# A change to a kernel

A Trainium2 kernel in raw Bass. Each change is traced through the code before it is run; then its result is given, and at the end why.

## The inputs

From the reference program:

~~~python
kernel_name = 'mk_flamingo_gated_d1_seqx_r4_503bc7'
~~~

The reference program's inputs, by name, type and shape:

~~~text
x: float32 [16, 256, 256]
ctx_1024: float32 [16, 120, 256]
g_xattn: float32 [1]
g_ffn: float32 [1]
L0_xattn_fm_w: float32 [16, 16]
L0_xattn_fm_b: float32 [16]
L0_xattn_fc_w: float32 [256, 512]
L0_xattn_fc_b: float32 [256]
L0_ffn_gate_query: float32 [16, 256]
L0_ffn_log_temp: float32 []
L0_ffn_w1: float32 [16, 256, 1024]
L0_ffn_b1: float32 [16, 1024]
L0_ffn_w2: float32 [16, 1024, 256]
L0_ffn_b2: float32 [16, 256]
~~~

## The kernel

This version passes the check below. Parts that the changes do not touch are left out, as marked.

~~~python
from contextlib import ExitStack
import numpy as np
import concourse.bass as bass
from concourse import mybir
F32 = mybir.dt.float32
F32R = mybir.dt.float32r
I32 = mybir.dt.int32
U32 = mybir.dt.uint32
ALU = mybir.AluOpType
ACT = mybir.ActivationFunctionType
AX = mybir.AxisListType.X
P = 128
B, N, D = 16, 256, 256
KC = 120
HEADS, HD = 16, 16
EXP = 2 * HD
HG = P // EXP
G = HEADS // HG
T = N // P
KD = D // P
E, FF = 16, 1024
M = FF // P
CAP = int(512 * 2.0 / E)
# ... lines 24 to 27 left out
class Arena:
    def __init__(self, nc, start, end):
        self.nc, self.at, self.end = nc, start, end
    def take(self, name, shape, dt=F32):
        size = 4 * int(np.prod(shape[1:]))
        size += -size % 32
        assert self.at + size <= self.end, (name, self.at + size, self.end)
        tensor = self.nc.alloc_sbuf_tensor_at(name, shape, dt, offset=self.at)
        self.at += size
        return tensor
# ... lines 38 to 44 left out
RAW = 4
# ... lines 46 to 61 left out
        at, count = ROUND_AT[n], IN_ROUND[n]
# ... lines 63 to 94 left out
    at, left = ROUND_AT[-1], M * RAW - ROUND_AT[-1]
# ... lines 96 to 106 left out
    at = M * e + m
# ... lines 108 to 118 left out
    at = 4 * (i - SINKHORN_AT) + c - 1
    return (at // 2, at % 2) if 0 <= at < 2 * SINKHORN else (None, None)
def uses(order, kinds):
    table = {}
    for i in ITERATIONS:
        for step, part, offset, c in order:
            n, phase = sinkhorn(i, c)
            if step in ("to_n", "to_e"):
                if phase == ("to_e", "to_n").index(step) and (n > 0 or phase == 1):
                    table[step, 0, n] = len(table)
            elif 0 <= i + offset < B:
                table[step, part, i + offset] = len(table)
    for step, part, b in window_steps():
        if step in kinds and (step not in ("fc", "logits") or in_a(b, part) == (order is A_ORDER)):
            table[step, part, b] = len(table)
    return table
# ... lines 135 to 139 left out
def attention_and_routing(nc, dram, keep, dying, live, arena):
    with ExitStack() as ctx:
        sb = arena.take
        def sb2(name, shape, dt=F32):
            return [arena.take(f"{name}{h}", shape, dt) for h in range(2)]
        def ps(name):
            return ctx.enter_context(nc.psum_tensor(name, [P, 512], F32))
        def sem(name):
            return ctx.enter_context(nc.semaphore(name))
        ident, logits = keep["ident"], keep["logits"]
# ... lines 150 to 174 left out
        router_w = sb("router_w", [P, KD, E])
        neg_half = sb("neg_half", [P, T])
        eps = sb("eps", [P, T])
        x_in = [dying.take(f"x_in{r}", [P, T, D]) for r in range(NX)]
        ctx_in = [dying.take(f"ctx_in{r}", [KC, D]) for r in range(NX)]
        xn = dying.take("xn", [P, T, D])
        xcT = dying.take("xcT", [P, KD, N + KC])
        xc_hi = dying.take("xc_hi", [P, KD, N + KC], F32R)
        xc_lo = dying.take("xc_lo", [P, KD, N + KC], F32R)
        feat = [dying.take(f"feat{r}", [P, G, N + KC]) for r in range(NF)]
        probT = [dying.take(f"probT{h}", [KC, HG, 2 * N]) for h in range(2)]
        v = [dying.take(f"v{p}", [KC, G * P]) for p in range(2)]
        max_rows = [dying.take(f"max_rows{p}", [P, N], F32R) for p in range(2)]
        x_bias = [live.take(f"x_bias{r}", [P, T, D]) for r in range(NB)]
        attn_raw = [live.take(f"attn_raw{p}", [P, G, N]) for p in range(2)]
        attnT = [live.take(f"attnT{p}", [P, G, N]) for p in range(2)]
        x1_out = [live.take(f"x1_out{p}", [P, T, D]) for p in range(2)]
# ... lines 192 to 204 left out
        x2T = sb("x2T", [P, KD * P])
# ... lines 206 to 226 left out
        tanh_f, slot_row, consts, b1 = (keep[n] for n in ("tanh_f", "slot_row", "consts", "b1"))
        w_in, w_hi, w_lo, stash = (keep[n] for n in ("w_in", "w_hi", "w_lo", "stash"))
        x_rows, x_hi, x_lo = (keep[n] for n in ("x_rows", "x_hi", "x_lo"))
# ... lines 230 to 262 left out
        xT_ps = score_ps[0]
# ... lines 264 to 282 left out
        e_max, e_shift, e_exp, e_sum, e_log, e_done = (per_half("e_" + n) for n in ("max", "shift", "exp", "sum", "log", "done"))
# ... lines 284 to 290 left out
        rows_in = [sem(f"rows_in{p}") for p in range(2)]
# ... lines 292 to 301 left out
        def wide(small):
# ... lines 303 to 318 left out
        def _(sp):
# ... lines 320 to 348 left out
            def load_w1(u):
# ... lines 350 to 352 left out
                sp.dma_start(w1_part(m).rearrange("p (k f) -> p k f", k=KD),
                             dram["w1"][u // M * D:u // M * D + D, m * P:m * P + P].rearrange("(k p) f -> p k f", p=P)
                             ).then_inc(w1_in[m], 16)
            def load_w0(m):
# ... lines 357 to 361 left out
                sp.dma_start(w0_rows[r][:, 0:D].rearrange("p (k f) -> p k f", k=KD),
# ... lines 363 to 415 left out
        def _(pool):
            pool.memset(ident[:, :], 0.0).then_inc(zeroed, 1)
            pool.wait_ge(zeroed, 1)
            pool.affine_select(out=ident[:, :], in_=ident[:, :], compare_op=ALU.not_equal, fill=1.0, base=0,
# ... lines 420 to 449 left out
            def split_max(b, t):
# ... lines 451 to 456 left out
                pool.tensor_tensor(max_parts[t][:, :, G:2 * G], neg_max[t][:, :, :], max_parts[t][:, :, 0:G],
                                   ALU.subtract).then_inc(max_split, 1)
# ... lines 459 to 469 left out
            def split_w1_lo(u):
                p, m = u // M % 2, u % M
                pool.wait_ge(w1_hi_done, u + 1)
                pool.tensor_tensor(w1_lo[p][:, m, :], w1_part(m), w1_hi[p][:, m, :].bitcast(F32), ALU.subtract
                                   ).then_inc(w1_done, 1)
            def split_w0_lo(m):
                pool.wait_ge(w0_hi_done, m + 1)
                pool.tensor_tensor(w_lo[0][:, m, :], w0_rows[m % 2][:, :], w_hi[0][:, m, :].bitcast(F32), ALU.subtract
                                   ).then_inc(w0_done, 1)
            def split_hidden(m):
                pool.wait_ge(h_hi_done, m + 1)
                pool.tensor_tensor(h_lo[m % 4], hidden[m % 2], h_hi[m % 4].bitcast(F32), ALU.subtract).then_inc(h_done_pool, 1)
            def fetch_late(n):
                e, h = VISITS[n]
                pool.wait_ge(rows_turned, KD * RAW)
# ... lines 485 to 487 left out
                for t in range(T * 2):
                    pool.indirect_dma_start(
                        out=x_rows[n][t][:, :], out_offset=None, in_=keep["x2_rows"],
                        in_offset=bass.IndirectOffsetOnAxis(ap=slot_row[:, e, 4 * h + t:4 * h + t + 1], axis=0)
                    ).then_inc(keep["rows_in"][n], 16)
            def fetch_rows(e):
# ... lines 494 to 497 left out
                if e >= 2:
                    pool.wait_ge(rows_turned, KD * (e - 1))
                for t in range(T * 2):
                    pool.indirect_dma_start(
                        out=x_rows[e % 2][t][:, :], out_offset=None, in_=keep["x2_rows"][0:HALF * N, :],
                        in_offset=bass.IndirectOffsetOnAxis(ap=slot_row[:, e, t:t + 1], axis=0)
                    ).then_inc(rows_in[e % 2], 16)
# ... lines 505 to 550 left out
        def _(act):
# ... lines 552 to 558 left out
            act.activation(block_hi[:, :, :], block_w[:, :, :], ACT.Copy).then_inc(block_hi_done, 1)
# ... lines 560 to 566 left out
            def take_max(b, t, before):
                act.wait_ge(a_filled, A_USE["maxT", t, b] + 1 + before)
                act.activation(max_rows[b % 2][:, t * P:t * P + P], bank_a[:, 0:P], ACT.Copy).then_inc(a_emptied, 1)
            def take_ctx(b):
                act.wait_ge(a_filled, A_USE["cT", 0, b] + 1)
                act.activation(xcT[:, :, N:], bank_a[:, P:P + KD * KC].rearrange("p (k c) -> p k c", k=KD), ACT.Copy
                               ).then_inc(a_emptied, 1)
            def take_x(b):
                act.wait_ge(v_filled, V_USE["xnT", 0, b] + 1)
                act.activation(xcT[:, :, 0:N], value_ps[:, :].rearrange("p (k n) -> p k n", k=KD), ACT.Copy
                               ).then_inc(v_emptied, 1)
            def round_inputs(b):
                act.wait_ge(a_emptied, A_USE["cT", 0, b] + 1)
                act.wait_ge(v_emptied, V_USE["xnT", 0, b] + 1)
                act.activation(xc_hi[:, :, :], xcT[:, :, :], ACT.Copy).then_inc(xc_hi_done, 1)
# ... lines 582 to 586 left out
            def take_keys(b):
                act.wait_ge(b_filled, B_USE["v", 0, b] + 1)
                act.activation(v[b % 2][:, :], bank_b[0:KC, :], ACT.Copy).then_inc(b_emptied, 1)
            def take_values(b, h):
# ... lines 591 to 593 left out
                act.activation(attn_raw[b % 2][:, 2 * h:2 * h + 2, :], value_ps[:, :].rearrange("p (g n) -> p g n", n=N),
                               ACT.Copy).then_inc(v_emptied, 1)
            def take_x2(b, t):
                act.wait_ge(v_filled, V_USE["x2T", t, b] + 1)
                act.activation(x2T[:, :], value_ps[:, 0:KD * P], ACT.Copy).then_inc(v_emptied, 1)
# ... lines 599 to 619 left out
            def split_w1_hi(u):
# ... lines 621 to 624 left out
                act.activation(w1_hi[p][:, m, :], w1_part(m), ACT.Copy).then_inc(w1_hi_done, 1)
            def split_w0_hi(m):
# ... lines 627 to 631 left out
                act.activation(w_hi[0][:, m, :], w0_rows[m % 2][:, :], ACT.Copy).then_inc(w0_hi_done, 1)
            def activate(m):
# ... lines 634 to 641 left out
                act.activation(hidden[m % 2], stash[0][:, m, :], ACT.Gelu_apprx_tanh, bias=consts[:, 0, m:m + 1]
                               ).then_inc(gelu_done, 1)
                act.wait_ge(gelu_done, m + 1)
                act.activation(h_hi[m % 4], hidden[m % 2], ACT.Copy).then_inc(h_hi_done, 1)
            def round_rows(e, k):
                act.wait_ge(rows_turned, KD * e + k + 1)
                act.activation(x_hi[e % 2][:, k, :], xT_ps[:, :], ACT.Copy).then_inc(rows_hi_done, 1)
            def keep_raw(e, m):
# ... lines 650 to 653 left out
                act.activation(stash[e][:, m, :], hidden_ps[m % 2][:, :], ACT.Copy).then_inc(raw_kept[m % 2], 1)
# ... lines 655 to 742 left out
        def _(pe):
            def key_max(b, c, g):
                t, f = c // 2, feat[b % NF]
                for i, j in enumerate(PAIRS[c % 2]):
                    rows = slice(EXP * j, EXP * j + EXP)
# ... lines 748 to 751 left out
            def score(b, q, half):
                g, f = 2 * (q // 2) + half, feat[b % NF]
                for i, j in enumerate(PAIRS[q % 2]):
                    rows = slice(EXP * j, EXP * j + EXP)
                    pe.matmul(score_ps[i][0:KC, half * N:half * N + N], f[rows, g, N:], f[rows, g, 0:N],
                              start=True, stop=False)
            def less_max(b, q, half):
                g = 2 * (q // 2) + half
                for i, j in enumerate(PAIRS[q % 2]):
                    rows = slice(EXP * j, EXP * j + EXP)
# ... lines 762 to 765 left out
            def turn_to_n(h, n):
                pe.wait_ge(e_done[h], n + 1)
                if h == 1:
                    dst = to_n_b
                elif ("to_n", 0, n) in A_USE:
                    dst = to_n_a[0]
                    pe.wait_ge(a_emptied, A_USE["to_n", 0, n])
                else:
                    dst = to_n_a[1]
                    pe.wait_ge(v_emptied, V_USE["to_n", 0, n])
                flat = over_e_out[h][:, :, :].rearrange("p q e -> p (q e)")
                for t in range(T):
                    ins = pe.transpose(dst[:, t * P:t * P + P], flat[:, t * P:t * P + P], ident[:, :])
# ... lines 779 to 784 left out
            def turn_to_e(h, n):
# ... lines 786 to 788 left out
                for t in range(T):
                    ins = pe.transpose(to_e_ps[h][:, t * P:t * P + P], over_n[h][:, t * P:t * P + P], ident[:, :])
# ... lines 791 to 794 left out
            def turn_slots(h):
                pe.wait_ge(listed[h], 2)
                for k, twice in enumerate((at_twice, top_twice)):
                    ins = pe.transpose(slot_ps[h][:, k * P:k * P + P], twice[h][:, :, :].rearrange("p a c -> p (a c)"),
                                       ident[:, :])
                ins.then_inc(slots_turned[h], 1)
            def turn_rows(e, k):
                if e == 0 and k == 0:
                    pe.wait_ge(exp_done, 2 * 4 * B)
                if k == 0:
                    if e == RAW:
                        pe.wait_ge(keep["rows_in"][0], 64)
                    else:
                        pe.wait_ge(rows_in[e % 2], 64 * (e // 2 + 1))
                pe.wait_ge(rows_done, KD * e + k)
                for t in range(2 * T):
                    ins = pe.transpose(xT_ps[:, t * P:t * P + P], x_rows[e % 2][t][:, k * P:k * P + P], ident[:, :])
                ins.then_inc(rows_turned, 1)
            def raw_step(e, m):
                u = M * e + m
                pe.wait_ge(w1_done, u + 1)
                if m == 0:
                    pe.wait_ge(rows_done, KD * e + KD)
# ... lines 818 to 821 left out
                for n, (d, w, x) in enumerate((d, w, x) for d in range(KD)
                                              for w, x in ((w1_hi, x_hi), (w1_hi, x_lo), (w1_lo, x_hi))):
                    ins = pe.matmul(hidden_ps[m % 2][:, :], w[e % 2][:, m, d * P:d * P + P], x[e % 2][:, d, :],
                                    start=(n == 0), stop=(n == 3 * KD - 1))
# ... lines 826 to 853 left out
            def turn_max(b, t):
                pe.wait_ge(a_emptied, A_USE["maxT", t, b])
                pe.wait_ge(max_split, T * b + t + 1)
                pe.transpose(bank_a[:, 0:P], max_parts[t][:, :, :].rearrange("p j e -> p (j e)"), ident[:, :]
                             ).then_inc(a_filled, 1)
            def turn_ctx(b, after):
                pe.wait_ge(a_emptied, A_USE["cT", 0, b] - after)
                pe.wait_ge(x_loaded[b % NX], 32 * (b // NX + 1))
                for k in range(KD):
                    ins = pe.transpose(bank_a[:, P + k * KC:P + k * KC + KC], ctx_in[b % NX][:, k * P:k * P + P],
                                       ident[0:KC, 0:KC])
                ins.then_inc(a_filled, 1)
            def turn_x(b):
                pe.wait_ge(v_emptied, V_USE["xnT", 0, b])
                pe.wait_ge(xn_done, b + 1)
                for k in range(KD):
                    for t in range(T):
                        ins = pe.transpose(value_ps[:, k * N + t * P:k * N + t * P + P], xn[:, t, k * P:k * P + P],
                                           ident[:, :])
# ... lines 873 to 883 left out
            def turn_keys(b):
# ... lines 885 to 887 left out
                for g in range(G):
                    ins = pe.transpose(bank_b[0:KC, g * P:g * P + P], feat[b % NF][:, g, N:], ident[:, :])
                ins.then_inc(b_filled, 1)
            def values(b, h):
# ... lines 892 to 894 left out
                for half in range(2):
                    g = 2 * h + half
                    for j in range(HG):
                        rows = slice(EXP * j, EXP * j + EXP)
# ... lines 899 to 901 left out
            def sums(b, h):
# ... lines 903 to 906 left out
                for half in range(2):
                    g = 2 * h + half
                    for t in range(T):
                        for j in range(HG):
                            rows = slice(EXP * j, EXP * j + EXP)
# ... lines 912 to 915 left out
            def logits_of(bank):
                for k in range(KD):
                    ins = pe.matmul(bank[:, D:D + E], x2T[:, k * P:k * P + P], router_w[:, k, :],
                                    start=(k == 0), stop=(k == KD - 1))
                return ins
            def project(b, t):
                bank, filled, emptied, use = rows_bank("fc", b, t)
# ... lines 923 to 925 left out
                if there(b - 1) and with_fc(b - 1):
                    pe.wait_ge(v_emptied, V_USE["x2T", t, b - 1] + 1)
                    logits_of(bank)
                pe.wait_ge(normed, 2 * b + 2)
                pe.wait_ge(weights_in, 2 * 16)
                for g in range(G):
                    ins = pe.matmul(bank[:, 0:D], attnT[b % 2][:, g, t * P:t * P + P], fc_w[:, g, :],
                                    start=(g == 0), stop=(g == G - 1))
                ins.then_inc(filled, 1)
            def turn_x2(b, t):
                pe.wait_ge(v_emptied, V_USE["x2T", t, b])
                pe.wait_ge(x2_done, T * b + t + 1)
                for k in range(KD):
                    ins = pe.transpose(value_ps[:, k * P:k * P + P], x2[t][:, k * P:k * P + P], ident[:, :])
                ins.then_inc(v_filled, 1)
            def route(b, t):
                bank, filled, emptied, use = rows_bank("logits", b, t)
                pe.wait_ge(emptied, use)
                pe.wait_ge(v_emptied, V_USE["x2T", t, b] + 1)
                logits_of(bank).then_inc(filled, 1)
# ... lines 946 to 957 left out
            def warm_up(n):
                for _ in range(n):
                    pe.matmul(sum_ps[:, 0:P], ident[:, :], ident[:, :], start=True, stop=True)
# ... lines 961 to 1018 left out
            for step, part, b in window_steps():
# ... lines 1020 to 1028 left out
                elif step == "turn":
                    turn_rows(part, b)
# ... lines 1031 to 1036 left out
                elif step == "warm":
                    for _ in range(part):
                        pe.matmul(score_ps[1][:, 0:P], ident[:, :], ident[:, :], start=True, stop=True)
# ... lines 1040 to 1050 left out
        def _(dve):
# ... lines 1052 to 1062 left out
            def norm_x(b):
# ... lines 1064 to 1066 left out
                for t in range(T):
                    ins = dve.tensor_scalar(xn[:, t, :], x_in[b % NX][:, t, :], mean_var1[:, t, 0:1], rstd1[:, t:t + 1],
                                            ALU.subtract, ALU.mult)
                ins.then_inc(xn_done, 1)
            def split_inputs(b):
                dve.wait_ge(xc_hi_done, b + 1)
                dve.tensor_tensor(xc_lo[:, :, :], xcT[:, :, :], xc_hi[:, :, :].bitcast(F32), ALU.subtract
# ... lines 1074 to 1087 left out
            def scale_logits(bank, b, t):
                return dve.tensor_scalar(logits[:, t, b, :], bank[:, D:D + E], inv_temp[:, 0:1], None, ALU.mult)
            def add_attention(b, t):
                n, p = T * b + t + 1, b % 2
                bank, filled, emptied, use = rows_bank("fc", b, t)
# ... lines 1093 to 1096 left out
                if there(b - 1) and with_fc(b - 1):
                    scale_logits(bank, b - 1, t)
                dve.scalar_tensor_tensor(x1_out[p][:, t, :], bank[:, 0:D], tanh_x[:, 0:1], x_bias[b % NB][:, t, :],
# ... lines 1100 to 1105 left out
            def norm_x2(b, t):
# ... lines 1107 to 1110 left out
                dve.tensor_scalar(x2[t][:, :], x1_out[b % 2][:, t, :], mean_var2[t][:, 0:1], rstd2[t][:, 0:1],
                                  ALU.subtract, ALU.mult).then_inc(x2_done, 1)
            def take_logits(b, t):
                bank, filled, emptied, use = rows_bank("logits", b, t)
                dve.wait_ge(filled, use + 1)
                scale_logits(bank, b, t).then_inc(emptied, 1)
# ... lines 1117 to 1140 left out
            blocks = [P, 2 * HG, 2, HD]
            dve.tensor_tensor(block_w[:, :, :].rearrange("p w (h s e) -> p (w h) s e", h=HG, s=2),
                              map_rows[:, :].rearrange("p (j s e) -> p j s e", j=1, s=1).to_broadcast(blocks),
                              block_mask[:, :].rearrange("p (j s e) -> p j s e", s=1, e=1).to_broadcast(blocks),
# ... lines 1145 to 1147 left out
            dve.tensor_tensor(block_lo[:, :, :], block_w[:, :, :], block_hi[:, :, :].bitcast(F32), ALU.subtract
# ... lines 1149 to 1155 left out
            def route_shift(h, n):
                if n == 0:
# ... lines 1158 to 1165 left out
                    for t in range(T):
                        ins = dve.tensor_tensor(
                            over_e[h][:, HALF * t:HALF * t + HALF, :], logits[:, t, HALF * h:HALF * h + HALF, :],
                            wide(over_e_max[h][:, :])[:, HALF * t:HALF * t + HALF, :], ALU.subtract)
                    ins.then_inc(e_shift[h], 1)
                else:
# ... lines 1172 to 1177 left out
                    ins = dve.tensor_tensor(over_e[h][:, :, :], groups(to_e_ps[h]), wide(over_e_max[h][:, :]), ALU.subtract)
# ... lines 1179 to 1185 left out
            def route_out(h, n):
                dve.wait_ge(e_log[h], n + 1)
                dve.tensor_tensor(over_e_out[h][:, :, :], over_e[h][:, :, :], wide(over_e_log[h][:, :]), ALU.subtract
# ... lines 1189 to 1192 left out
            def take_to_n(n):
                if ("to_n", 0, n) in A_USE:
                    dve.wait_ge(a_filled, A_USE["to_n", 0, n] + 1)
                    src, left = to_n_a[0], a_emptied
                else:
                    dve.wait_ge(v_filled, V_USE["to_n", 0, n] + 1)
                    src, left = to_n_a[1], v_emptied
                dve.tensor_reduce(neg_top[0][:, :], src, AX, ALU.max, negate=True)
                dve.tensor_copy(over_n_in[:, :], src).then_inc(left, 1)
            def route_norm(h, n):
                dve.wait_ge(n_log[h], n + 1)
                dve.tensor_scalar(over_n[h][:, :], to_n_b if h == 1 else over_n_in[:, :], neg_top[h][:, 0:1],
                                  over_n_log[h][:, 0:1], ALU.add, ALU.subtract).then_inc(n_done[h], 1)
            def top_round(h, r):
                eight = slice(8 * r, 8 * r + 8)
# ... lines 1208 to 1222 left out
            def keep_slots(h):
                dve.wait_ge(slots_turned[h], 1)
                for u in range(2):
                    half = slice(CAP * u, CAP * u + CAP)
                    for k in range(2):
                        src = slot_ps[h][half, k * P:k * P + P].rearrange("p (t q e) -> p q e t", q=2, e=E)[:, u, :, :]
                        if k == 0:
                            dve.tensor_copy(slot_row[half, :, 4 * h:4 * h + 4], src)
                        else:
                            ins = dve.tensor_scalar(consts[half, :, M + 4 * h:M + 4 * h + 4], src,
                                                    tanh_f[half, 0:1], None, ALU.mult)
                ins.then_inc(slots_kept[h], 1)
            def split_rows(e, k):
                dve.wait_ge(rows_hi_done, KD * e + k + 1)
                dve.tensor_tensor(x_lo[e % 2][:, k, :], xT_ps[:, :], x_hi[e % 2][:, k, :].bitcast(F32), ALU.subtract
                                  ).then_inc(rows_done, 1)
            def split_hidden(m):
                dve.wait_ge(h_hi_done, m + 1)
                dve.tensor_tensor(h_lo[m % 4], hidden[m % 2], h_hi[m % 4].bitcast(F32), ALU.subtract).then_inc(h_done_dve, 1)
# ... lines 1242 to 1247 left out
            def number_rows():
# ... lines 1249 to 1256 left out
                dve.tensor_copy(consts[:, :, 0:M], b1[:, :].rearrange("p (e m) -> p e m", m=M))
# ... lines 1258 to 1286 left out
                        add_attention(i - 2, 0)
                    if phase == 1:
                        route_norm(0, n)
                    for r in top_rounds(i, c):
                        top_round(0, r)
                    if i == 1 and c == 0:
                        number_rows()
                    if i == B - 1 and c == 2:
                        list_slots(0)
            keep_slots(0)
            for step, part, b in window_steps():
                if step == "fc":
                    add_attention(b, part)
                elif step == "x2":
                    norm_x2(b, part)
                elif step == "logits":
                    take_logits(b, part)
                elif step == "sums":
                    invert_sums(b)
                elif step == "normed":
                    dve.wait_ge(recip_in[b % 2], 16 * HG * (b // 2 + 1))
                    dve.wait_ge(v_emptied, V_USE["values", 1, b] + 1)
                    dve.wait_ge(b_filled, B_USE["fc", 1, b - 2] + 1)
                    dve.tensor_tensor(attnT[b % 2][:, 2:4, :], attn_raw[b % 2][:, 2:4, :], recip_rows[b % 2][:, 2:4, :],
                                      ALU.mult).then_inc(normed, 1)
                elif step == "turn":
                    split_rows(part, b)
                elif step == "keep" and not kept_by_act(part, b):
                    keep_raw(part, b)
                elif step == "affinity":
                    for r in range(CAP // 8):
                        top_round(1, r)
                    list_slots(1)
                elif step == "slots":
                    keep_slots(1)
                elif step == "activate" and b >= 4:
                    split_hidden(b)
                elif step == "shift":
                    route_shift(1, part)
                elif step == "sum":
                    route_sum(1, part)
                    route_out(1, part)
                elif step == "to_n":
                    route_neg_top(part)
                elif step == "norm":
                    route_norm(1, part)
TS = E * CAP // 2 // P
HS = TS * P
HELD = 4
LAST_TILES = (0, 2, 1, 3)
def expert_steps():
    def a(e, ms):
        return [(e, 0, m) for m in ms]
    def b(e, ms):
        return [(e, 1, m) for m in ms]
    def in_turn(first, second):
        return [step for pair in zip(first, second) for step in pair]
    early, late, every = range(M // 2), range(M // 2, M), range(M)
    order = b(0, early)
    for e in range(1, RAW):
        order += in_turn(b(e - 1, late), a(e, early)) + in_turn(b(e, early), a(e, late))
    order += b(RAW - 1, late)
    for e in range(RAW, E):
        order += a(e, every) + b(e, every)
    return order
ORDER = expert_steps()
AT = {step: q for q, step in enumerate(ORDER)}
AT.update({(0, 0, m): m - M for m in range(M)})
FULL = [q for q, (e, h, _) in enumerate(ORDER) if h == 1 or e >= RAW]
FULL_NO = {q: f for f, q in enumerate(FULL)}
VISITS = [(e, h) for e in range(E) for h in range(2) if h == 1 or e >= RAW]
VISIT_NO = {visit: n for n, visit in enumerate(VISITS)}
LAST = {AT[e, h, M - 1]: (e, h) for e in range(E) for h in range(2)}
BIASED = {q + (2 if e < RAW else 3): (e, h) for q, (e, h) in LAST.items()}
def split_positions():
    table, at = {}, -1
    for e in range(1, E):
        free = AT[e - 2, 1, M - 1] if e >= 2 else -M
        for m in range(M):
            at = max(at + (1 if e == 1 and m < M // 2 else 2), free + 3)
# ... lines 1367 to 1377 stand in the diff
    w_in, w_loaded = keep["w_in"][m % W_RING], keep["w_loaded"][m % W_RING]
    sp.dma_start(w_in[:, 0:D].rearrange("p (k f) -> p k f", k=KD),
# ... lines 1380 to 1396 stand in the diff
    with ExitStack() as ctx:
        def sb2(name, shape, dt=F32):
            return [arena.take(f"{name}{h}", shape, dt) for h in range(2)]
        def sem(name):
# ... lines 1401 to 1417 stand in the diff
        w_hi_done, w_done = sem("w_hi_done"), sem("w_done")
        x_turned, x_hi_done, x_done = sem("x_turned"), sem("x_hi_done"), sem("x_done")
        hidden_done, gelu_done = sem("hidden_done"), sem("gelu_done")
        h_hi_done, h_done = sem("h_hi_done"), sem("h_done")
        out_added, biased, scaled = sem("out_added"), sem("biased"), sem("scaled")
        last_tiled, last_biased = sem("last_tiled"), sem("last_biased")
        scattered = [[sem(f"scattered{h}{t}") for t in range(TS)] for h in range(2)]
        block = ctx.enter_context(nc.Block())
        @block.sync
        def _(sp):
            def load_b2(e):
                if e >= 2:
                    sp.wait_ge(biased, 4 * e - 4)
                sp.dma_start(b2[e % 2][:, :], dram["b2"][e:e + 1, :].to_broadcast([P, D])).then_inc(b2_in[e % 2], 16)
            load_b2(0)
            for e in range(1, E):
                for m in range(M):
                    if e > 1 or m >= W_RING:
                        sp.wait_ge(w_done, w_no(e, m) + 1 - W_RING)
                        load_weights(sp, dram, keep, e, m)
                    if m == M // 2:
                        load_b2(e)
            for h in range(2):
                for t in range(TS):
                    sp.wait_ge(scattered[h][t], 16 * E)
        @block.gpsimd
        def _(pool):
            def split_w_lo(e, m):
                pool.wait_ge(w_hi_done, w_no(e, m) + 1)
                pool.tensor_tensor(w_lo[e % 2][:, m, :], w_in[m % W_RING][:, :], w_hi[e % 2][:, m, :].bitcast(F32),
                                   ALU.subtract).then_inc(w_done, 1)
# ... lines 1449 to 1455 stand in the diff
                        in_offset=bass.IndirectOffsetOnAxis(ap=slot_row[:, e, TS * h + t:TS * h + t + 1], axis=0)
                    ).then_inc(rows_in[n % 2], 16)
            def add_rows(e, h, tiles=range(TS)):
                n = 2 * e + h
                for i, t in enumerate(tiles):
                    pool.wait_ge(scaled, TS * n + i + 1)
                    if e > 0:
                        pool.wait_ge(scattered[h][t], 16 * e)
                    pool.indirect_dma_start(
                        out=dram["out"],
                        out_offset=bass.IndirectOffsetOnAxis(ap=slot_row[:, e, TS * h + t:TS * h + t + 1], axis=0),
                        in_=o_rows[h][t][:, :], in_offset=None, compute_op=ALU.add
                    ).then_inc(scattered[h][t], 16)
            for q, (e, h, m) in enumerate(ORDER):
                if m == 0 and (e, h) in VISIT_NO and VISIT_NO[e, h] + 2 < len(VISITS):
                    fetch_rows(VISIT_NO[e, h] + 2)
                if q in SPLITS:
                    split_w_lo(*SPLITS[q])
                if q in ADDS:
                    add_rows(*ADDS[q])
            add_rows(E - 1, 1, LAST_TILES)
        @block.scalar
        def _(act):
            def split_w_hi(e, m):
                act.wait_ge(w_loaded[m % W_RING], 32 * (w_no(e, m) // W_RING + 1))
                if e >= 2:
# ... lines 1482 to 1489 stand in the diff
                    if e > 0:
                        act.wait_ge(scattered[h][t], 16 * e)
                    act.activation(o_rows[h][t][:, :], o_sum[h][:, t * D:t * D + D], ACT.Copy,
                                   scale=consts[:, e, M + TS * h + t:M + TS * h + t + 1]).then_inc(scaled, 1)
            for q, (e, h, m) in enumerate(ORDER):
                if q >= 2:
                    act.wait_ge(h_done, q - 1)
                if q in FULL_NO:
                    f = FULL_NO[q]
                    act.wait_ge(hidden_done, f + 1)
                    act.activation(hidden[q % 2][:, :], hidden_ps[f % 2][:, :], ACT.Gelu_apprx_tanh,
                                   bias=consts[:, e, m:m + 1]).then_inc(gelu_done, 1)
                else:
                    act.activation(hidden[q % 2][:, :], stash[e][:, m, :], ACT.Gelu_apprx_tanh,
                                   bias=consts[:, e, m:m + 1]).then_inc(gelu_done, 1)
                if q >= 4:
                    act.wait_ge(out_added, q - 3)
                act.wait_ge(gelu_done, q + 1)
                act.activation(h_hi[q % 4][:, :], hidden[q % 2][:, :], ACT.Copy).then_inc(h_hi_done, 1)
                if q in TURNS:
                    round_x(*TURNS[q])
                if q in SCALES:
                    scale_out(*SCALES[q])
                if q in SPLITS:
                    split_w_hi(*SPLITS[q])
            for n, t in enumerate(LAST_TILES):
                act.wait_ge(last_biased, n + 1)
                act.wait_ge(scattered[1][t], 16 * (E - 1))
                act.activation(o_rows[1][t][:, :], o_sum[1][:, t * D:t * D + D], ACT.Copy,
                               scale=consts[:, E - 1, M + TS + t:M + TS + t + 1]).then_inc(scaled, 1)
        @block.vector
# ... lines 1521 to 1528 stand in the diff
                    dve.wait_ge(out_added, AT[e, h, M - 1] + 1)
                dve.wait_ge(b2_in[e % 2], 16 * (e // 2 + 1))
                if e > 0:
                    dve.wait_ge(scaled, TS * (n - 2) + TS)
                for i in range(2):
                    dve.tensor_tensor(o_sum[h][:, 512 * i:512 * i + 512].rearrange("p (t d) -> p t d", d=D),
                                      out_ps[h][i][:, :].rearrange("p (t d) -> p t d", d=D),
                                      b2[e % 2][:, :].rearrange("p (t d) -> p t d", t=1).to_broadcast([P, 2, D]),
                                      ALU.add).then_inc(biased, 1)
            for q in range(len(ORDER)):
                dve.wait_ge(h_hi_done, q + 1)
                dve.tensor_tensor(h_lo[q % 4][:, :], hidden[q % 2][:, :], h_hi[q % 4][:, :].bitcast(F32), ALU.subtract
                                  ).then_inc(h_done, 1)
                if q in BIASED:
# ... lines 1543 to 1548 stand in the diff
                dve.wait_ge(last_tiled, n + 1)
                dve.tensor_tensor(o_sum[1][:, t * D:t * D + D], out_ps[1][t // 2][:, (t % 2) * D:(t % 2) * D + D],
# ... lines 1551 to 1564 stand in the diff
                if e > 0:
                    pe.wait_ge(w_done, w_no(e, m) + 1)
                if m == 0 and n > 0:
                    pe.wait_ge(x_done, KD * n)
                if f >= 2:
                    pe.wait_ge(gelu_done, FULL[f - 2] + 1)
                for i, (d, w, x) in enumerate((d, w, x) for d in range(KD)
                                              for w, x in ((w_hi, x_hi), (w_hi, x_lo), (w_lo, x_hi))):
                    ins = pe.matmul(hidden_ps[f % 2][:, :], w[e % 2][:, m, d * P:d * P + P], x[n % 2][:, d, :],
                                    start=(i == 0), stop=(i == 3 * KD - 1))
                ins.then_inc(hidden_done, 1)
            def out_tile(q, t):
                e, h, m = ORDER[q]
                for i, (x, w) in enumerate(((h_hi, w_hi), (h_hi, w_lo), (h_lo, w_hi))):
                    ins = pe.matmul(out_ps[h][t // 2][:, (t % 2) * D:(t % 2) * D + D],
                                    x[q % 4][:, t * P:t * P + P], w[e % 2][:, m, D:2 * D],
                                    start=(m == 0 and i == 0 and t % 2 == 0), stop=(m == M - 1 and i == 2),
                                    skip_group_check=True)
                return ins
            def out_step(q):
                e, h, m = ORDER[q]
                pe.wait_ge(h_done, q + 1)
                if e > 0 and q not in FULL_NO:
                    pe.wait_ge(w_done, w_no(e, m) + 1)
                if m == 0 and e > 0:
                    pe.wait_ge(biased, 2 * (2 * e + h) - 2)
                for t in range(TS):
                    ins = out_tile(q, t)
                ins.then_inc(out_added, 1)
            for q in range(len(ORDER)):
                if q in FULL_NO:
# ... lines 1596 to 1603 stand in the diff
                for q in range(len(ORDER) - HELD, len(ORDER)):
                    if n == 0:
                        pe.wait_ge(h_done, q + 1)
                    ins = out_tile(q, t)
                ins.then_inc(last_tiled, 1)
def flamingo_layer(nc, dram):
    start = nc.sbuf_base + -nc.sbuf_base % 32
    tables = Arena(nc, start, nc.sbuf_usable_end)
    keep = {
        "ident": tables.take("ident", [P, P]),
        "tanh_f": tables.take("tanh_f", [P, 1]),
        "spare_dve": tables.take("spare_dve", [P, 1]),
        "logits": tables.take("logits", [P, T, B, E]),
        "slot_row": tables.take("slot_row", [P, E, 2 * TS], I32),
        "consts": tables.take("consts", [P, E, M + 2 * TS]),
        "b1": tables.take("b1", [P, E * M]),
        "w_in": [tables.take(f"w_in{i}", [P, 2 * D]) for i in range(W_RING)],
        "x2_rows": dram["x1"].rearrange("r (t d) -> (r t) d", t=T),
    }
# ... lines 1623 to 1629 stand in the diff
    live_at = tables.at
    w0_hi, w0_lo = (tables.take(n, [P, M, 2 * D], F32R) for n in ("w_hi0", "w_lo0"))
    keep["w_hi"], keep["w_lo"] = [w0_hi, w1_hi], [w0_lo, w1_lo]
    live = Arena(nc, live_at, tables.at)
    rest = tables.at
    with ExitStack() as ctx:
        keep["first_banks"] = [ctx.enter_context(nc.psum_tensor(f"first_bank{i}", [P, 512], F32)) for i in range(2)]
        keep["w_loaded"] = [ctx.enter_context(nc.semaphore(f"w_loaded{r}")) for r in range(W_RING)]
        keep["rows_in"] = [ctx.enter_context(nc.semaphore(f"late_rows_in{p}")) for p in range(2)]
        attention_and_routing(nc, dram, keep, dying, live, Arena(nc, rest, nc.sbuf_usable_end))
        experts(nc, dram, keep, Arena(nc, rest, nc.sbuf_usable_end))
def kernel(**inputs):
    import concourse.bacc as bacc
    from concourse.bass_utils import run_bass_kernel_spmd
    def a(name):
        return np.asarray(inputs[name])
    arrays = {
        "x": a("x").reshape(B * N, D),
        "ctx": a("ctx_1024").reshape(B * KC, D),
        "g_xattn": a("g_xattn").reshape(1),
        "g_ffn": a("g_ffn").reshape(1),
        "fm_wT": np.tile(a("L0_xattn_fm_w").T, (P // HD, 1)),
        "fm_b": np.tile(a("L0_xattn_fm_b").reshape(HD, 1), (P // HD, 1)),
        "fc_wT": a("L0_xattn_fc_w").T,
        "fc_b": a("L0_xattn_fc_b"),
        "gate_queryT": a("L0_ffn_gate_query").T,
        "log_temp": a("L0_ffn_log_temp").reshape(1),
        "w1": a("L0_ffn_w1").reshape(E * D, FF),
        "b1": a("L0_ffn_b1").reshape(E * M, P).T,
        "w2": a("L0_ffn_w2").reshape(E * FF, D),
        "b2": a("L0_ffn_b2"),
    }
    arrays = {f"in_{n}": np.ascontiguousarray(v) for n, v in arrays.items()}
    nc = bacc.Bacc("TRN2", target_bir_lowering=False, num_devices=1)
    dram = {n[3:]: nc.dram_tensor(n, v.shape, mybir.dt.from_np(v.dtype), kind="ExternalInput").ap()
            for n, v in arrays.items()}
    dram["x1"] = nc.dram_tensor("x1_scratch", (B * P, T * D), F32, kind="Internal").ap()
    dram["slot_index"] = nc.dram_tensor("slot_index_scratch", (B * E, CAP), F32, kind="Internal").ap()
    dram["out"] = nc.dram_tensor("out_x", (B * N, D), F32, kind="ExternalOutput").ap()
    flamingo_layer(nc, dram)
    result = run_bass_kernel_spmd(nc, [arrays], core_ids=[0])
    return result.results[0]["out_x"].reshape(B, N, D)
~~~

## The check

Each version is built for the chip and then run in the instruction-level simulator with its race detector on. The run must end, and the outputs must be finite and agree with the reference within bounds. A version can fail by a data race, a semaphore race, a deadlock, NaN or inf, wrong values, a read of memory that it has not written, or a refusal by the build. The simulator fills memory that was never written with NaN and refuses most reads of bytes that still belong to an earlier tile.

## Change 1, to the kernel above

~~~diff
--- before.py
+++ after.py
@@ -1367,11 +1367,23 @@
             table[at] = (e, m)
     return table
 def turn_positions():
-    table = {}
+    rounds, blocks = {}, {}
     for n, (e, h) in enumerate(VISITS[:-1]):
+        at = [AT[e, h, m] for m in range(M)]
+        if n == 0:
+            shares, first_round = ((at[0], 4), (at[1], 4), (at[2], 4), (at[3], 4)), 4
+        else:
+            before = [AT[(*VISITS[n - 1], m)] for m in range(M)]
+            shares = ((before[5], 2 if n > 1 else 0), (before[6], 3), (before[7], 3), (at[0], 3 if n > 1 else 4),
+                      (at[1], 3), (at[2], 2 if n > 1 else 3))
+            first_round = 3
         for k in range(KD):
-            table[AT[e, h, 2 * k + 1]] = (n + 1, k)
-    return table
+            rounds[at[first_round + k]] = (n + 1, k)
+        done = 0
+        for q, share in shares:
+            blocks[q] = (n + 1, range(done, done + share))
+            done += share
+    return rounds, blocks
 def w_no(e, m):
     return M * (e - 1) + m
 def load_weights(sp, dram, keep, e, m):
@@ -1380,17 +1392,17 @@
                  dram["w1"][e * D:e * D + D, m * P:m * P + P].rearrange("(k p) f -> p k f", p=P)).then_inc(w_loaded, 16)
     sp.dma_start(w_in[:, D:2 * D], dram["w2"][e * FF + m * P:e * FF + m * P + P, :]).then_inc(w_loaded, 16)
 SPLITS = split_positions()
-TURNS = turn_positions()
+TURNS, BLOCKS = turn_positions()
 def scale_positions():
     taken, scales, adds = set(SPLITS) | set(TURNS), {}, {}
     for q in sorted(LAST):
         for part in range(2):
-            at = q + 5 + part
+            at = q + 6 + part
             if LAST[q][0] < RAW:
                 at = next(p for p in range(q + 4, q + 16) if p not in taken)
                 taken.add(at)
             scales[at] = (*LAST[q], part)
-        adds[max(at + 1, q + 7)] = LAST[q]
+        adds[max(at + 1, q + 8)] = LAST[q]
     return scales, adds
 SCALES, ADDS = scale_positions()
 def experts(nc, dram, keep, arena):
@@ -1401,17 +1413,17 @@
             return ctx.enter_context(nc.semaphore(name))
         def bank(name):
             return ctx.enter_context(nc.psum_tensor(name, [P, 512], F32))
-        ident, slot_row, consts = keep["ident"], keep["slot_row"], keep["consts"]
+        slot_row, consts = keep["slot_row"], keep["consts"]
         w_in, w_hi, w_lo, stash = (keep[n] for n in ("w_in", "w_hi", "w_lo", "stash"))
         x_rows, x_hi, x_lo = (keep[n] for n in ("x_rows", "x_hi", "x_lo"))
         hidden = sb2("hidden", [P, HS])
         h_hi = [arena.take(f"h_hi{i}", [P, HS], F32R) for i in range(4)]
         h_lo = [arena.take(f"h_lo{i}", [P, HS], F32R) for i in range(4)]
+        xT = arena.take("xT", [P, KD, HS])
         b2 = sb2("b2", [P, D])
         o_sum = sb2("o_sum", [P, 2 * 512])
         o_rows = [[arena.take(f"o_rows{h}{t}", [P, D]) for t in range(TS)] for h in range(2)]
         hidden_ps = [bank(f"ex_hidden_ps{i}") for i in range(2)]
-        xT_ps = [bank(f"ex_xT_ps{k}") for k in range(KD)]
         out_ps = [keep["first_banks"], [bank(f"out_ps1{i}") for i in range(2)]]
         w_loaded, rows_in = keep["w_loaded"], keep["rows_in"]
         b2_in = [sem(f"b2_in{i}") for i in range(2)]
@@ -1449,7 +1461,7 @@
             def fetch_rows(n):
                 e, h = VISITS[n]
                 if n >= 3:
-                    pool.wait_ge(x_turned, KD * (n - 3) + KD)
+                    pool.wait_ge(x_turned, 4 * 4 * (n - 2))
                 for t in range(TS):
                     pool.indirect_dma_start(
                         out=x_rows[n % 2][t][:, :], out_offset=None, in_=keep["x2_rows"],
@@ -1482,8 +1494,8 @@
                     act.wait_ge(out_added, AT[e - 2, 1, M - 1] + 1)
                 act.activation(w_hi[e % 2][:, m, :], w_in[m % W_RING][:, :], ACT.Copy).then_inc(w_hi_done, 1)
             def round_x(n, k):
-                act.wait_ge(x_turned, KD * (n - 1) + k + 1)
-                act.activation(x_hi[n % 2][:, k, :], xT_ps[k][:, :], ACT.Copy).then_inc(x_hi_done, 1)
+                act.wait_ge(x_turned, 4 * 4 * n)
+                act.activation(x_hi[n % 2][:, k, :], xT[:, k, :], ACT.Copy).then_inc(x_hi_done, 1)
             def scale_out(e, h, part):
                 for t in range(2 * part, 2 * part + 2):
                     act.wait_ge(biased, 2 * (2 * e + h) + part + 1)
@@ -1521,8 +1533,18 @@
         def _(dve):
             def split_x_lo(n, k):
                 dve.wait_ge(x_hi_done, KD * (n - 1) + k + 1)
-                dve.tensor_tensor(x_lo[n % 2][:, k, :], xT_ps[k][:, :], x_hi[n % 2][:, k, :].bitcast(F32), ALU.subtract
+                dve.tensor_tensor(x_lo[n % 2][:, k, :], xT[:, k, :], x_hi[n % 2][:, k, :].bitcast(F32), ALU.subtract
                                   ).then_inc(x_done, 1)
+            def turn_blocks(n, some):
+                src = keep["x_wide"][n % 2][:, :, :].rearrange("p t (k f) -> p t k f", k=KD)
+                dst = xT[:, :, :].rearrange("p k (t s) -> p t k s", t=TS)
+                for ij in some:
+                    i, j = slice(32 * (ij // 4), 32 * (ij // 4) + 32), slice(32 * (ij % 4), 32 * (ij % 4) + 32)
+                    if ij == 0:
+                        dve.wait_ge(rows_in[n % 2], 64 * (n // 2 + 1))
+                        if n >= 2:
+                            dve.wait_ge(x_done, KD * (n - 1))
+                    dve.transpose(dst[j, :, :, i], src[i, :, :, j]).then_inc(x_turned, 1)
             def add_b2(e, h):
                 n = 2 * e + h
                 if AT[e, h, M - 1] >= 0:
@@ -1543,6 +1565,8 @@
                     add_b2(*BIASED[q])
                 if q - 1 in TURNS:
                     split_x_lo(*TURNS[q - 1])
+                if q in BLOCKS:
+                    turn_blocks(*BLOCKS[q])
             dve.wait_ge(b2_in[1], 16 * (E // 2))
             dve.wait_ge(scaled, TS * (2 * E - 3) + TS)
             for n, t in enumerate(LAST_TILES):
@@ -1551,14 +1575,6 @@
                                   b2[1][:, :], ALU.add).then_inc(last_biased, 1)
         @block.tensor
         def _(pe):
-            def turn_rows(n, k):
-                if k == 0:
-                    pe.wait_ge(rows_in[n % 2], 64 * (n // 2 + 1))
-                if n >= 2:
-                    pe.wait_ge(x_done, KD * (n - 2) + k + 1)
-                for t in range(TS):
-                    ins = pe.transpose(xT_ps[k][:, t * P:t * P + P], x_rows[n % 2][t][:, k * P:k * P + P], ident[:, :])
-                ins.then_inc(x_turned, 1)
             def hidden_step(q):
                 e, h, m = ORDER[q]
                 n, f = VISIT_NO[e, h], FULL_NO[q]
@@ -1596,8 +1612,6 @@
                     hidden_step(q)
                 if 2 <= q < len(ORDER) - HELD + 2:
                     out_step(q - 2)
-                if q in TURNS:
-                    turn_rows(*TURNS[q])
             for n, t in enumerate(LAST_TILES):
                 if n >= 2:
                     pe.wait_ge(last_biased, n - 1)
@@ -1623,7 +1637,8 @@
     stash_at = tables.at
     keep["stash"] = [tables.take(f"stash{e}", [P, M, HS]) for e in range(RAW)]
     dying = Arena(nc, stash_at, tables.at)
-    keep["x_rows"] = [[tables.take(f"x_rows{p}{t}", [P, D]) for t in range(TS)] for p in range(2)]
+    keep["x_wide"] = [tables.take(f"x_rows{p}", [P, TS, D]) for p in range(2)]
+    keep["x_rows"] = [[wide[:, t, :] for t in range(TS)] for wide in keep["x_wide"]]
     for name in ("x_hi", "x_lo"):
         keep[name] = [tables.take(f"ex_{name}{p}", [P, KD, HS], F32R) for p in range(2)]
     w1_hi, w1_lo = (tables.take(n, [P, M, 2 * D], F32R) for n in ("w_hi1", "w_lo1"))
~~~

### Trace

1. The diff, hunk by hunk.
   - `turn_positions` now returns `rounds` (kept as `TURNS`) and `BLOCKS`, which maps a position q to a visit and a range of block numbers.
   - `scale_positions`: q+5 becomes q+6, q+7 becomes q+8.
   - `experts`: `ident` and the two banks `xT_ps` go; the SBUF tensor `xT` [P, 2, 512] comes.
   - `fetch_rows` waits for `x_turned` 16*(n-2).
   - `round_x` waits for 16*n and reads `xT`.
   - `split_x_lo` reads `xT`. New `turn_blocks` on VectorE increments `x_turned` and is called after the split.
   - `turn_rows` and its call leave TensorE.
   - `x_rows` become slices of `x_wide` [P, 4, 256].

2. Constants: CAP = 64, TS = 4, HS = 512, M = 8, KD = 2. ORDER has 60 entries for e < 4, then 16 per expert, 252 in all. Visits: 0..3 are (0,1)..(3,1), then (4,0), (4,1) and so on. Visit 0 sits at q = 0,1,2,3,4,6,8,10; visit 1 at 12,14,...,26; visit 2 at 28,...,42; visit 4 at 60..67.

3. Do the shares cover 16 blocks, with 0 first?
   - Visit 1: q = 0..3, 4 each; rounds at 4 and 6.
   - Visit 2: (6,0), (8,3), (10,3), (12,4), (14,3), (16,3) = 16; rounds at 18 and 20.
   - Later: 2+3+3+3+3+2 = 16, for visit 5 at 57..59 if the positions were consecutive.

   Correction to that last item: visit 3 is at 44,...,58, so its m = 5..7 are 54, 56, 58, followed by 60, 61, 62 and rounds at 63, 64. A visit's positions 0..2 (0..3 for visit 0) and 5..7 never share a key, so no `BLOCKS` entry is overwritten.

4. Is the block transpose the right mapping? `src[i, :, :, j]` is [32, 4, 2, 32] over p t k f, and `dst[j, :, :, i]` is [32, 4, 2, 32] over p t k s. Each 32x32 block swaps partition and last dim, so xT[f, k, 128t+s] = x_rows[t][s, 128k+f], the layout the PE gave. The Trainium skill says that VectorE transposes 32x32 blocks only, SBUF to SBUF; each operand starts at a multiple of 32 partitions and has three free dims. There is one tensor input, so two inputs in different quadrants do not arise. The sixteen (i, j) pairs write disjoint parts and cover `xT`. Mapping holds; how the builder treats the extra dims is not printed.

5. Rows: who fills them, and does the read wait? `dve.wait_ge(rows_in[n % 2], 64 * (n // 2 + 1))` stands at block 0, ahead of the other blocks on the queue. Visit 1 needs 64 on `rows_in[1]`, visit 2 needs 128 on `rows_in[0]`: the same counts TensorE used. The new slices of `x_wide` name the bytes the gathers write. Refill: `fetch_rows(3)` waits for 16, which is visit 1's sixteen blocks; `fetch_rows(4)` waits for 32, visit 2's blocks. In general 16*(n-2) covers the visit in the same slot. Closed.

6. Is `xT` overwritten too early? Visit n's block 0 waits for `x_done` >= 2*(n-1). Visit 2: both splits of visit 1 (at q = 5 and 7) precede q = 8. Steady state: a round at p+4 splits at p+5, and in the loop the split is written before `turn_blocks` at p+5, so the wait is met by an earlier instruction. Each split waited for `x_hi_done`, so ScalarE's reads have finished as well. Read side: `round_x` waits for all 16*n and `split_x_lo` follows through `x_hi_done`, so the same-engine write-then-read has a semaphore path. Closed.

7. With the PE turn gone, what orders `x_hi[n % 2]` against the matmuls of visit n-2? Formerly `x_turned` came from TensorE, behind them. Now ScalarE reaches `round_x` only after `act.wait_ge(hidden_done, f + 1)` at the same q, which is a FULL step of visit n-1. The Trainium skill states that matmuls complete in program order, so visit n-2's reads are over. Visit 2 at q = 18: visit 0's last hidden step was q = 10. `x_lo` inherits this through `x_hi_done`. The new reader is unchanged: `hidden_step` still waits for `x_done` KD*n. Closed by the hidden wait.

8. Cycles? VectorE at q = 54 needs gather 5, issued by Pool at q = 44 after 16*3 turned, which visit 3's blocks finished at VectorE q = 32. Pool at q needs at most ScalarE at q, which needs VectorE at q-2. Steady: VectorE p+5 depends on Pool at p. Hidden at p+8 needs splits at p+4 and p+5. No edge goes forward in q, and at one q they run only from TensorE to ScalarE to VectorE or Pool. No cycle.

9. Scales and adds. SPLITS for e = 1 take 0..3, 5, 7, 9, 11; then 13..27 odd, 29..43, 45..59, 61..75. With TURNS 4, 6, 18, 20, 34, 36, 50, 52, 63, 64:
   - (0,0): 8, 10, add 11; (0,1): 14, 16, add 18.
   - (1,0): 24, 26; (1,1): 30, 32; (2,0): 40, 42; (2,1): 46, 48; (3,0): 56, 58.
   - (3,1), q = 58: 62, 66, add 67; (4,0), q = 67: 73, 74, add 75.

   The order stays ascending, so the `scaled` counts match. `add_b2` of (4,1) at 78 needs (3,1) scaled by 66. The last, (15,0): q = 243, scales 249 and 250, add 251, inside 252. (15,1) goes through the tail. Closed.

10. Space. Tables: 4672 bytes small, stash 65536, `x_wide` 8192, x_hi/x_lo 16384, weights 65536 = 160320, plus 2048*W_RING. The indexing needs W_RING to divide 8, and 8 would have overflowed before the change, so at most 4: 168512. Experts: hidden 4096, h_hi and h_lo 16384, b2 2048, o_sum 8192, o_rows 8192, xT 4096 = 43008. Sum 211520, against about 212992 (208 KiB) with a small base. It fits by about 1.4 KiB; the base is not printed. PSUM use falls.

11. Nothing found breaks. The riskiest new access is ScalarE's write of `x_hi` without TensorE behind `x_turned`; `act.wait_ge(hidden_done, f + 1)` closes it. What stays open is the builder's handling of the multi-dim transpose and the tight space. A pass is expected.

Verdict before the run: it passes the check (chance of passing: 83 in 100).

### Result

The version passed the check. It also gave the right result on a Trainium2 chip.

## Why change 1 passed

A near version failed with a data race:

~~~text
RaceCondition: Single-core race (core 0)
WRITE(xT_7573) without proper synchronization with prior op READ(xT_7573) which is DVE instruction #676, but this WRITE is only synchronized with DVE instructions through #674.
Prior Instruction I-11517 : DVE TensorTensor wait:S[x_hi_done]>=1 out=[dt.float32r@ex_x_lo1_69_set:[[1024, 128], [1, 512]]] in=[dt.float32@xT_7573_set:[[1024, 128], [1, 512]], dt.float32@ex_x_hi1_67_set:[[1024, 128], [1, 512]]] op=AluOpType.subtract  update:S[x_done]++1
[cut]
~~~

From that version to this one:

~~~diff
--- before.py
+++ after.py
@@ -1375,5 +1375,6 @@
         else:
             before = [AT[(*VISITS[n - 1], m)] for m in range(M)]
-            shares = ((before[5], 2), (before[6], 3), (before[7], 3), (at[0], 3), (at[1], 3), (at[2], 2))
+            shares = ((before[5], 2 if n > 1 else 0), (before[6], 3), (before[7], 3), (at[0], 3 if n > 1 else 4),
+                      (at[1], 3), (at[2], 2 if n > 1 else 3))
             first_round = 3
         for k in range(KD):
@@ -1543,5 +1544,5 @@
                         dve.wait_ge(rows_in[n % 2], 64 * (n // 2 + 1))
                         if n >= 2:
-                            dve.wait_ge(x_hi_done, KD * (n - 1))
+                            dve.wait_ge(x_done, KD * (n - 1))
                     dve.transpose(dst[j, :, :, i], src[i, :, :, j]).then_inc(x_turned, 1)
             def add_b2(e, h):
~~~

`xT` is a single buffer, so visit 2's transposes overwrite bytes that visit 1's `split_x_lo` reads on the same engine. The line that holds this is `dve.wait_ge(x_done, KD * (n - 1))`: for n = 2 it asks for 2, so both splits have completed. It can be met because the share at q = 6 is 0. Visit 1's rounds sit at q = 4 and 6, its splits at q = 5 and 7, and the first block of visit 2 comes at q = 8, after both splits in the queue.

The near version waited on `x_hi_done`, which counts ScalarE's reads only, and put two blocks at q = 6. The message names the read: the split with `wait:S[x_hi_done]>=1`, visit 1, k = 0. The write is not identified; likely it is visit 2's first block. The rule comes from the message: a later VectorE write needs synchronization with an earlier VectorE read. The Trainium skill says the drain is no data-visibility fence, but its measurements are of read-after-write, so this pair's effect on a chip is open.

Both edits are needed (not run): the `x_done` wait with two blocks at q = 6 would wait for the split at q = 7, later on the same queue. The empty share with the old wait would leave the k = 1 split's read at q = 7 unordered before the block at q = 8, since `x_hi_done` and `h_hi_done` reach VectorE only through its q = 6 work. The near version, with neither edit, also put the k = 1 split after the blocks that overwrite its input.

The trace in hindsight. Step 6 decided it, with step 3's "(6,0)" supplying the empty share.

False positions, none changing the finding:
- Step 2: "ORDER has 60 entries for e < 4" and "252 in all"; they are 56 and 248. (4,0) is at 56..63, not "60..67".
- Step 3: visit 3 is 44, 46, 48, 50, 52, 53, 54, 55; visit 5's blocks are at 53..58, rounds at 59 and 60, not "63, 64".
- Step 8: "VectorE at q = 54" is 53. "ScalarE at q, which needs VectorE at q-2" misses `round_x`: at q = 4, and at each first round from q = 59 on, it needs the blocks at q-1, which is still an earlier position.
- Step 9: (3,1) scales at 62 and 64, adds at 65; (4,0) at 69, 70, 71; (4,1) is biased at 74; (15,0) ends at q = 239, scales 245 and 246, adds at 247.

Step 10 inferred the unprinted `W_RING`. The pass settles the fit and the build's acceptance of the transpose.

To carry over. When a transpose moves onto the engine that also reads its single destination buffer, check that a wait or an explicit drain orders the refill after that engine's own reads, not only after another reader's, and that those reads stand earlier in its queue.
